# Splitting the first pair's degree sums between two engines, taking the low half of x1 straight from PSUM, and reordering vector-engine work in the pair loop

A Trainium2 kernel in raw Bass, reviewed for correctness before it was run.

## The reference

~~~python
import numpy as np
import jax
import jax.numpy as jnp
def _softmax(x, axis=-1):
    return jax.nn.softmax(x, axis=axis)
def _gelu(x):
    return jax.nn.gelu(x, approximate=True)
def _silu(x):
    return jax.nn.silu(x)
def _sigmoid(x):
    return jax.nn.sigmoid(x)
def _layernorm(x, axis=-1, eps=1e-05):
    m = jnp.mean(x, axis=axis, keepdims=True)
    v = jnp.var(x, axis=axis, keepdims=True)
    return (x - m) / jnp.sqrt(v + eps)
def _scatter_add(tgt, idx, src, axis=0):
    return tgt.at[idx].add(src)
def _segment_sum(src, seg, n):
    return jax.ops.segment_sum(src, seg, n)
kernel_name = 'mk_adj_resnorm_d2_adj_r2_6cdda7'
def setup_inputs(seed: int=0):
    np.random.seed(seed)
    _w = jnp.asarray
    def _rec_inputs():
        import jax
        import jax.numpy as jnp
        _gk = jax.random.key(seed)
        x = -0.0002928 + 1 * jax.random.normal(jax.random.fold_in(_gk, 1), (16, 512, 128), jnp.float32)
        _w = (1.0 + jnp.arange(512, dtype=jnp.float32)) ** (-0.5)
        _w = _w / _w.mean()
        _pij = jnp.clip(0.00390625 * _w[:, None] * _w[None, :], 0.0, 1.0)
        _a = jax.random.uniform(jax.random.fold_in(_gk, 2), (16, 512, 512)) < _pij
        _a = jnp.logical_or(_a, jnp.swapaxes(_a, -1, -2))
        _a = jnp.logical_or(_a, jnp.eye(512, dtype=bool))
        _af = _a.astype(jnp.float32)
        _af = _af * jax.random.uniform(jax.random.fold_in(_gk, 3), (16, 512, 512), jnp.float32, 0.05, 1)
        adj = _af
        return (x, adj)
    x, adj = _rec_inputs()
    def _L0_gnn_setup():
        import jax, jax.numpy as jnp
        import numpy as np
        IN_DIM = 128
        OUT_DIM = 128
        key = jax.random.key(seed)
        k1, k2, k3, k4 = jax.random.split(key, 4)
        B, N = (8, 1024)
        X = jax.random.normal(k1, (B, N, IN_DIM), dtype=jnp.float32)
        adj = jax.random.uniform(k2, (B, N, N), dtype=jnp.float32)
        bound = 1.0 / np.sqrt(IN_DIM)
        W = jax.random.uniform(k3, (OUT_DIM, IN_DIM), minval=-bound, maxval=bound, dtype=jnp.float32)
        b = jax.random.uniform(k4, (OUT_DIM,), minval=-bound, maxval=bound, dtype=jnp.float32)
        return {'X': X, 'adj': adj, 'W': W, 'b': b}
    _L0_gnn_all = _L0_gnn_setup()
    _L0_gnn_in = {k: v for k, v in _L0_gnn_all.items() if k in ('W', 'b')}
    del _L0_gnn_all
    def _L1_gnn_setup():
        import jax, jax.numpy as jnp
        import numpy as np
        from jax import lax
        DIM = 128
        EPS = 1e-05
        def _bn(h, g, b, m, v):
            scale = g / jnp.sqrt(v + EPS)
            return h * scale[None, :, None] + (b - m * scale)[None, :, None]
        def _conv1d(h, w, pad):
            return lax.conv_general_dilated(h, w, window_strides=(1,), padding=[(pad, pad)], dimension_numbers=('NCH', 'OIH', 'NCH'))
        key = jax.random.key(seed)
        ks = jax.random.split(key, 16)
        bs, n, d = (16, 1024, DIM)
        s = 0.05
        return {'x': jax.random.normal(ks[0], (bs, n, d), jnp.float32), 'mask': jnp.ones((bs, n, n), jnp.float32), 'w_se': jax.random.normal(ks[1], (3, d), jnp.float32) * s, 'b_se': jnp.zeros((3,), jnp.float32), 'conv1_w': jax.random.normal(ks[2], (d, d, 1), jnp.float32) * s, 'bn1_g': jnp.ones((d,), jnp.float32), 'bn1_b': jnp.zeros((d,), jnp.float32), 'bn1_m': jnp.zeros((d,), jnp.float32), 'bn1_v': jnp.ones((d,), jnp.float32), 'conv2_w': jax.random.normal(ks[3], (d, d, 17), jnp.float32) * s, 'bn2_g': jnp.ones((d,), jnp.float32), 'bn2_b': jnp.zeros((d,), jnp.float32), 'bn2_m': jnp.zeros((d,), jnp.float32), 'bn2_v': jnp.ones((d,), jnp.float32), 'w_msg': jax.random.normal(ks[4], (d, d), jnp.float32) * s, 'b_msg': jnp.zeros((d,), jnp.float32), 'w_ih': jax.random.normal(ks[5], (3 * d, 2 * d), jnp.float32) * s, 'b_ih': jnp.zeros((3 * d,), jnp.float32), 'w_hh': jax.random.normal(ks[6], (3 * d, d), jnp.float32) * s, 'b_hh': jnp.zeros((3 * d,), jnp.float32)}
    _L1_gnn_all = _L1_gnn_setup()
    _L1_gnn_in = {k: v for k, v in _L1_gnn_all.items() if k in ('w_se', 'b_se', 'conv1_w', 'bn1_g', 'bn1_b', 'bn1_m', 'bn1_v', 'conv2_w', 'bn2_g', 'bn2_b', 'bn2_m', 'bn2_v', 'w_msg', 'b_msg', 'w_ih', 'b_ih', 'w_hh', 'b_hh')}
    del _L1_gnn_all
    return {'x': x, 'adj': adj, 'L0_gnn_W': _L0_gnn_in['W'], 'L0_gnn_b': _L0_gnn_in['b'], 'L1_gnn_w_se': _L1_gnn_in['w_se'], 'L1_gnn_b_se': _L1_gnn_in['b_se'], 'L1_gnn_conv1_w': _L1_gnn_in['conv1_w'], 'L1_gnn_bn1_g': _L1_gnn_in['bn1_g'], 'L1_gnn_bn1_b': _L1_gnn_in['bn1_b'], 'L1_gnn_bn1_m': _L1_gnn_in['bn1_m'], 'L1_gnn_bn1_v': _L1_gnn_in['bn1_v'], 'L1_gnn_conv2_w': _L1_gnn_in['conv2_w'], 'L1_gnn_bn2_g': _L1_gnn_in['bn2_g'], 'L1_gnn_bn2_b': _L1_gnn_in['bn2_b'], 'L1_gnn_bn2_m': _L1_gnn_in['bn2_m'], 'L1_gnn_bn2_v': _L1_gnn_in['bn2_v'], 'L1_gnn_w_msg': _L1_gnn_in['w_msg'], 'L1_gnn_b_msg': _L1_gnn_in['b_msg'], 'L1_gnn_w_ih': _L1_gnn_in['w_ih'], 'L1_gnn_b_ih': _L1_gnn_in['b_ih'], 'L1_gnn_w_hh': _L1_gnn_in['w_hh'], 'L1_gnn_b_hh': _L1_gnn_in['b_hh']}
def reference(x, adj, L0_gnn_W, L0_gnn_b, L1_gnn_w_se, L1_gnn_b_se, L1_gnn_conv1_w, L1_gnn_bn1_g, L1_gnn_bn1_b, L1_gnn_bn1_m, L1_gnn_bn1_v, L1_gnn_conv2_w, L1_gnn_bn2_g, L1_gnn_bn2_b, L1_gnn_bn2_m, L1_gnn_bn2_v, L1_gnn_w_msg, L1_gnn_b_msg, L1_gnn_w_ih, L1_gnn_b_ih, L1_gnn_w_hh, L1_gnn_b_hh):
    import jax
    import jax.numpy as jnp
    def _L0_gnn_ref(X, adj, W, b):
        import jax, jax.numpy as jnp
        import numpy as np
        IN_DIM = 128
        OUT_DIM = 128
        N = adj.shape[-1]
        adj_hat = adj + jnp.eye(N, dtype=adj.dtype)
        d = jnp.sum(adj_hat, axis=-1) ** (-0.5)
        adj_norm = d[..., :, None] * adj_hat * d[..., None, :]
        H = jnp.matmul(adj_norm, X)
        out = jnp.einsum('bnf,of->bno', H, W) + b
        return jax.nn.relu(out)
    def _L1_gnn_ref(x, mask, w_se, b_se, conv1_w, bn1_g, bn1_b, bn1_m, bn1_v, conv2_w, bn2_g, bn2_b, bn2_m, bn2_v, w_msg, b_msg, w_ih, b_ih, w_hh, b_hh):
        import jax, jax.numpy as jnp
        import numpy as np
        from jax import lax
        DIM = 128
        EPS = 1e-05
        def _bn(h, g, b, m, v):
            scale = g / jnp.sqrt(v + EPS)
            return h * scale[None, :, None] + (b - m * scale)[None, :, None]
        def _conv1d(h, w, pad):
            return lax.conv_general_dilated(h, w, window_strides=(1,), padding=[(pad, pad)], dimension_numbers=('NCH', 'OIH', 'NCH'))
        d = x.shape[-1]
        xc = jnp.transpose(x, (0, 2, 1))
        h = _bn(_conv1d(xc, conv1_w, 0), bn1_g, bn1_b, bn1_m, bn1_v)
        h = jax.nn.relu(h)
        h = _bn(_conv1d(h, conv2_w, 8), bn2_g, bn2_b, bn2_m, bn2_v)
        x_conv = jnp.transpose(jax.nn.relu(h + xc), (0, 2, 1))
        s = x @ w_se.T + b_se
        sq = jnp.sum(s * s, axis=-1)
        dist = sq[:, :, None] + sq[:, None, :] - 2.0 * jnp.einsum('bnd,bmd->bnm', s, s)
        A = jnp.exp(-dist) * mask
        msg = jax.nn.relu(x @ w_msg.T + b_msg)
        x_nmp = jnp.einsum('bnm,bmd->bnd', A, msg)
        x_in = jnp.concatenate([x_conv, x_nmp], axis=-1)
        gi = x_in @ w_ih.T + b_ih
        gh = x @ w_hh.T + b_hh
        gi_r, gi_z, gi_n = (gi[..., :d], gi[..., d:2 * d], gi[..., 2 * d:])
        gh_r, gh_z, gh_n = (gh[..., :d], gh[..., d:2 * d], gh[..., 2 * d:])
        r = jax.nn.sigmoid(gi_r + gh_r)
        z = jax.nn.sigmoid(gi_z + gh_z)
        nn_ = jnp.tanh(gi_n + r * gh_n)
        return (1.0 - z) * nn_ + z * x
    x = _layernorm(x + _L0_gnn_ref(x, adj, L0_gnn_W, L0_gnn_b), axis=-1)
    x = _layernorm(x + _L1_gnn_ref(x, adj, L1_gnn_w_se, L1_gnn_b_se, L1_gnn_conv1_w, L1_gnn_bn1_g, L1_gnn_bn1_b, L1_gnn_bn1_m, L1_gnn_bn1_v, L1_gnn_conv2_w, L1_gnn_bn2_g, L1_gnn_bn2_b, L1_gnn_bn2_m, L1_gnn_bn2_v, L1_gnn_w_msg, L1_gnn_b_msg, L1_gnn_w_ih, L1_gnn_b_ih, L1_gnn_w_hh, L1_gnn_b_hh), axis=-1)
    return x
_drawn_inputs = setup_inputs
def setup_inputs(seed=0):
    import zlib
    import numpy as np
    out = dict(_drawn_inputs(seed))
    spreads = {'L1_gnn_b_se': (0.0, 0.8),
     'L1_gnn_bn1_g': (1.0, 0.6),
     'L1_gnn_bn1_b': (0.0, 0.416),
     'L1_gnn_bn1_m': (0.0, 0.378),
     'L1_gnn_bn1_v': (1.0, 0.6),
     'L1_gnn_bn2_g': (1.0, 0.578),
     'L1_gnn_bn2_b': (0.0, 0.744),
     'L1_gnn_bn2_m': (0.0, 0.574),
     'L1_gnn_bn2_v': (1.0, 0.6),
     'L1_gnn_b_msg': (0.0, 0.605),
     'L1_gnn_b_ih': (0.0, 0.27),
     'L1_gnn_b_hh': (0.0, 0.398)}
    factors = {}
    for name, (base, spread) in spreads.items():
        noise = np.random.default_rng([zlib.crc32(name.encode()), seed]).standard_normal(out[name].shape)
        drawn = base * np.exp(spread * noise) if base else spread * noise
        out[name] = jnp.asarray(drawn.astype(out[name].dtype))
    for name, factor in factors.items():
        out[name] = (out[name] * factor).astype(out[name].dtype)
    return out
~~~

## The kernel before

This version passed the check below.

Parts that the change does not touch are left out, as marked.

~~~python
from contextlib import ExitStack
import concourse.bass as bass
from concourse import mybir
FP32 = mybir.dt.float32
FP32R = mybir.dt.float32r
ACT = mybir.ActivationFunctionType
ALU = mybir.AluOpType
G, N, D, TAPS, SE = 16, 512, 128, 17, 3
P = 128
NB = N // P
PAIRS = G // 2
HALO = TAPS // 2
TAP_GROUPS = -(-TAPS // 3)
PRODUCTS = (TAP_GROUPS,) * 3 + (TAPS // 3,)
PADDED = N + 2 * HALO + 2
WIN = N + 2 * HALO
EPS = 1e-5
COLUMNS = {"wmsgT": D, "wseT": SE, "coef": 8, "bih": 3, "bhh": 3, "bn": 8}
DIST_ROWS = 8 * SE
def distance_factors():
    import numpy as np
    hi, lo, minus = (1, 0, 0), (-1, 1, 0), (0, 0, -1)
# ... lines 23 to 35 left out
def gnn_kernel(nc, t, out):
    ctx = ExitStack()
    with ctx:
        def sb(name, shape, dt=FP32):
            return ctx.enter_context(nc.sbuf_tensor(name, shape, dt))
        def sem(name):
            return ctx.enter_context(nc.semaphore(name))
# ... lines 43 to 65 left out
        adjT = two("adjT", [P, NB, N])
        adjN = sb("adjN", [P, NB, N])
        xT = two("xT", [P, N])
        xN = two("xN", [P, NB, D])
        deg = two("deg", [P, NB])
        dinv = two("dinv", [P, NB])
        yd = outN = two("yd", [P, NB, D])
# ... lines 73 to 79 left out
        x1l_pair = [sb(f"x1l_{par}", [P, 2, N], FP32R) for par in range(2)]
        x1T = [[v[:, s] for s in range(2)] for v in x1T_pair]
        x1h = [[v[:, s] for s in range(2)] for v in x1h_pair]
        x1l = [[v[:, s] for s in range(2)] for v in x1l_pair]
        hT = two("hT", [P, PADDED])
        diff2, sum1, diff1 = two("diff2", [P, WIN]), two("sum1", [P, WIN]), two("diff1", [P, WIN])
# ... lines 86 to 101 left out
        e1 = e2 = y1 = [gate_tiles[:, 2, s] for s in range(2)]
        early = em_both[:].rearrange("p s b n -> p (s b n)")
        w2 = early[:, 0:3 * TAP_GROUPS * D].rearrange("p (k o) -> p k o", o=D)
        at = 3 * TAP_GROUPS * D
        w2_plus = early[:, at:at + TAP_GROUPS * D].rearrange("p (k o) -> p k o", o=D)
        early = gate_tiles[:].rearrange("p a s n -> p (a s n)")
        staged = early[:, 0:10 * D]
        wih = early[:, 0:6 * D].rearrange("p (k o) -> p k o", k=2)
        whh, w1 = early[:, 6 * D:9 * D], early[:, 9 * D:10 * D]
        w2_minus = early[:, 10 * D:16 * D].rearrange("p (k o) -> p k o", o=D)
        ps = ctx.enter_context(nc.psum_tensor("ps", [P, 8, N], FP32))
        X1_BANK, MSG_BANK, Y1_BANK, ADJ_BANK, Y_BANK = (4, 5), (4, 5), (6, 3), (4, 5), (4, 5)
        CONV1_BANK, EMBED_BANK, GATHER_BANK = 6, 7, (6, 7)
        GATE_R, GATE_Z, GATE_HN, GATE_IN = range(4)
        def bank(i):
            return ps[:, i, :]
        first_in, columns_in, staged_in, taps_in = sem("first_in"), sem("columns_in"), sem("staged_in"), sem("taps_in")
        b0_in, bmsg_in, bse_in = sem("b0_in"), sem("bmsg_in"), sem("bse_in")
        wse_ok, taps_step, w_hi, w_lo = sem("wse_ok"), sem("taps_step"), sem("w_hi"), sem("w_lo")
        fold_ok, fold_step = sem("fold_ok"), sem("fold_step")
        half_ok, fold_var, fold_pow = sem("half_ok"), sem("fold_var"), sem("fold_pow")
        halo_ok, bse_zero, tap_zero = sem("halo_ok"), sem("bse_zero"), sem("tap_zero")
        adjN_in = sem("adjN_in")
        adjT_in = [sem(f"adjT_in{s}") for s in range(2)]
        xT_in = [sem(f"xT_in{s}") for s in range(2)]
        xN_in = [sem(f"xN_in{s}") for s in range(2)]
        out_stored = [sem(f"out_stored{s}") for s in range(2)]
        deg_ok, deg1_ok, dinv_ok, y_mm, yd_ok, l0_mm, z1_ok, z2_ok, z3_ok, y0_ok = (sem(x) for x in (
            "deg_ok deg1_ok dinv_ok y_mm yd_ok l0_mm z1_ok z2_ok z3_ok y0_ok").split())
        mv_ok, var_ok, rstd_ok, shift_ok, x1N_ok = (sem(x) for x in "mv_ok var_ok rstd_ok shift_ok x1N_ok".split())
        x1_mm, x1T_ok, x1h_ok, x1l_ok, c1_mm, h_ok, s_mm, sqr_ok, slin_ok, msg_mm, mb_ok, msg_ok = (sem(x) for x in (
            "x1_mm x1T_ok x1h_ok x1l_ok c1_mm h_ok s_mm sqr_ok slin_ok msg_mm mb_ok msg_ok").split())
        diff2_ok, diff2h_ok, diff2l_ok, sum1_ok, sum1h_ok, sum1l_ok, diff1_ok, diff1h_ok, diff1l_ok = (sem(x) for x in (
            "diff2_ok diff2h_ok diff2l_ok sum1_ok sum1h_ok sum1l_ok diff1_ok diff1h_ok diff1l_ok").split())
        su_ok, suh_ok, suR_ok, suL_ok, dR_ok, dL_ok, dist_mm, exp_ok, em_ok, nm_mm, nmh_ok, nml_ok = (sem(x) for x in (
            "su_ok suh_ok suR_ok suL_ok dR_ok dL_ok dist_mm exp_ok em_ok nm_mm nmh_ok nml_ok").split())
        c2_mm, gc_step, xch_ok, xc_ok, xcl_ok = (sem(x) for x in "c2_mm gc_step xch_ok xc_ok xcl_ok".split())
        r_mm, z_mm, hn_mm, in_mm, tr_ok, tz_ok, tr1_ok, q1_ok, q2_ok, n_ok, e1_ok, e2_ok, e3_ok, y1_ok, y1_mm = (
            sem(x) for x in "r_mm z_mm hn_mm in_mm tr_ok tz_ok tr1_ok q1_ok q2_ok n_ok e1_ok e2_ok e3_ok y1_ok y1_mm".split())
        mv1_ok, var1_ok, rstd1_ok, shift1_ok, out_ok = (sem(x) for x in "mv1_ok var1_ok rstd1_ok shift1_ok out_ok".split())
        w2_halves = [[v[:, sum(PRODUCTS[:i]):sum(PRODUCTS[:i + 1]), :] for v in (w2h, w2l)] for i in range(4)]
        weight_halves = [
# ... lines 144 to 149 left out
        def pair_loop(eng, body):
# ... lines 151 to 154 left out
            body(PAIRS - 1, 1, last=True)
        @block.sync
        def _(sync):
            def load_features(pair, s, reuse):
                g = bass.ds(pair * 2 + s, 1)
                if reuse:
                    sync.wait_ge(y_mm, after(pair - 1, s))
                sync.dma_start(xT[s][:], t["xT"][g].rearrange("a p n -> p (a n)")).then_inc(xT_in[s], 16)
            def load_nodes(pair, s, reuse):
                g = bass.ds(pair * 2 + s, 1)
                if reuse:
                    sync.wait_ge(y0_ok, after(pair - 1, s))
                sync.dma_start(xN[s][:], t["xN"][g].rearrange("a (b p) n -> p (a b) n", p=P)).then_inc(xN_in[s], 16)
            def load_degrees(pair, s, reuse):
                if reuse:
                    sync.wait_ge(deg_ok, pair * 2 + s)
                sync.dma_start(adjN[:], t["adjN"][bass.ds(pair * 2 + s, 1)].rearrange("a (b p) n -> p (a b) n", p=P)).then_inc(adjN_in, 16)
            def load_edges(pair, s, reuse):
                if reuse:
                    sync.wait_ge(em_ok, after(pair - 1, s))
                sync.dma_start(adjT[s][:], t["adjT"][bass.ds(pair * 2 + s, 1)].rearrange("a (b p) n -> p (a b) n", p=P)).then_inc(adjT_in[s], 16)
            def store(pair, s):
                sync.wait_ge(out_ok, after(pair, s))
                sync.dma_start(out[bass.ds(pair * 2 + s, 1)].rearrange("a (b p) d -> p (a b) d", p=P), outN[s][:]).then_inc(out_stored[s], 16)
            def body(pair, par, first=False, last=False):
                if not last:
                    load_degrees(pair + 1, 0, True)
                    for s in range(2):
                        load_features(pair + 1, s, True)
                        load_nodes(pair + 1, s, True)
                    load_degrees(pair + 1, 1, True)
                if not first:
                    store(pair - 1, 0)
                    store(pair - 1, 1)
                if not last:
                    load_edges(pair + 1, 0, True)
                    load_edges(pair + 1, 1, True)
            sync.dma_start(first_weights[:], t["first_weights"]).then_inc(first_in, 16)
            load_degrees(0, 0, False)
            load_features(0, 0, False)
            load_edges(0, 0, False)
            load_features(0, 1, False)
            load_degrees(0, 1, True)
            sync.dma_start(columns[:], t["columns"]).then_inc(columns_in, 16)
            sync.dma_start(b0_rep[:], t["b0"].partition_broadcast(P)).then_inc(b0_in, 16)
            load_nodes(0, 0, False)
            load_edges(0, 1, False)
            sync.dma_start(staged, t["staged"]).then_inc(staged_in, 16)
            sync.wait_ge(bse_zero, 1)
            sync.dma_start(bse_col[0:DIST_ROWS, :], t["bse"]).then_inc(bse_in, 16)
            load_nodes(0, 1, False)
            sync.dma_start(w2[:, 0:TAPS, :], t["w2T"]).then_inc(taps_in, 16)
            sync.dma_start(bmsg_rep[:], t["bmsg"].partition_broadcast(P)).then_inc(bmsg_in, 16)
            pair_loop(sync, body)
            for s in range(2):
                store(PAIRS - 1, s)
            for s in range(2):
                sync.wait_ge(out_stored[s], 16 * PAIRS)
        @block.tensor
        def _(pe):
            def split3(o, wh, wl, parts, start, stop):
                nc.tensor.matmul(o, wh, parts[0], start=start, stop=False)
                nc.tensor.matmul(o, wh, parts[1], start=False, stop=False)
# ... lines 218 to 232 left out
            def transpose_x1(pair, s):
                pe.wait_ge(x1N_ok, after(pair, s))
                for b in range(NB):
                    mm = nc.tensor.transpose(bank(X1_BANK[s])[:, b * P:(b + 1) * P], x1N[s][:, b, :], ident)
                mm.then_inc(x1_mm, 1)
            def x1_products(pair, par, s, first):
                xs = (x1h[par][s], x1l[par][s])
                pe.wait_ge(x1h_ok, after(pair, s))
                pe.wait_ge(x1l_ok, after(pair, s))
                if s == 0 and not first:
                    pe.wait_ge(nml_ok, after(pair - 1, 1))
# ... lines 244 to 251 left out
            def messages(pair, par, s):
                pe.wait_ge(x1T_ok, after(pair, s))
                for b in range(NB):
                    mm = nc.tensor.matmul(bank(MSG_BANK[s])[:, b * D:(b + 1) * D], x1T[par][s][:, b * P:(b + 1) * P], wmsgT,
                                          start=True, stop=True)
                mm.then_inc(msg_mm, 1)
# ... lines 258 to 300 left out
            def gate(pair, par, s, g):
# ... lines 302 to 306 left out
                if s == 1:
                    pe.wait_ge((tr_ok, tz_ok)[g], after(pair, 0))
                split3(bank(g), whhh[:, cols(g)], whhl[:, cols(g)], (x1h[par][s], x1l[par][s]), True, False)
                split3(bank(g), wihh[:, 0, cols(g)], wihl[:, 0, cols(g)], (xch[s][:], xcl[s][:]), False, False)
                split3(bank(g), wihh[:, 1, cols(g)], wihl[:, 1, cols(g)], (nmh[s][:], nml[s][:]), False, True).then_inc((r_mm, z_mm)[g], 1)
            def gates_n(pair, par, s):
                if s == 1:
                    pe.wait_ge(q1_ok, after(pair, 0))
                split3(bank(GATE_HN), whhh[:, cols(2)], whhl[:, cols(2)], (x1h[par][s], x1l[par][s]), True, True).then_inc(hn_mm, 1)
                if s == 1:
                    pe.wait_ge(q2_ok, after(pair, 0))
# ... lines 318 to 367 left out
            for s in range(2):
                first_layer_in(0, s)
                first_layer_adj(0, s)
            transpose_x1(0, 0)
            pe.wait_ge(w_hi, X1_WEIGHTS)
            pe.wait_ge(w_lo, X1_WEIGHTS)
            pe.wait_ge(columns_in, 16)
            x1_products(0, 0, 0, True)
            transpose_x1(0, 1)
            messages(0, 0, 0)
            x1_products(0, 0, 1, True)
            messages(0, 0, 1)
            pair_loop(pe, body)
            transpose_y1(PAIRS - 1, 1)
        @block.scalar
        def _(act):
            def scaled_blocks(out_, src, rs, sh):
                for b in range(NB):
                    i = nc.scalar.activation(out_[:, b, :], src[:, b, :], ACT.Identity, bias=sh[:, b:b + 1], scale=rs[:, b:b + 1])
                return i
            def degree(pair, s):
                act.wait_ge(adjN_in, (pair * 2 + (s + 1)) * 16)
                for b in range(NB):
                    i = nc.scalar.activation(adjN[:, b, :], adjN[:, b, :], ACT.Copy, accum_out=deg[s][:, b:b + 1])
                i.then_inc(deg_ok, 1)
            def weights_hi(start, stop):
                for dst, src, factor in weight_halves[start:stop]:
                    nc.scalar.activation(dst[0], src, ACT.Copy, scale=factor).then_inc(w_hi, 1)
            def x1_norm(pair, s):
                act.wait_ge(shift_ok, after(pair, s))
                scaled_blocks(x1N[s], y0[s], rstd[s], shift[s]).then_inc(x1N_ok, 1)
            def x1_out(pair, par, s, reuse):
                act.wait_ge(x1_mm, after(pair, s))
                if reuse:
                    act.wait_ge(y1_ok, after(pair - 2, s))
                nc.scalar.activation(x1T[par][s], bank(X1_BANK[s]), ACT.Copy).then_inc(x1T_ok, 1)
                nc.scalar.activation(x1h[par][s], bank(X1_BANK[s]), ACT.Copy).then_inc(x1h_ok, 1)
            def conv1_out(pair, s, first):
                act.wait_ge(c1_mm, after(pair, s))
                if not first:
                    act.wait_ge(sum1_ok, after(pair - 1, s))
                    act.wait_ge(diff1_ok, after(pair - 1, s))
                    act.wait_ge(diff2_ok, after(pair - 1, s))
                nc.scalar.activation(hT[s][:, HALO:HALO + N], bank(CONV1_BANK), ACT.Relu, bias=bn_fac[:, 1:2],
                                     scale=bn_fac[:, 0:1]).then_inc(h_ok, 1)
            def window_hi(pair, s, src, dst, src_ok, dst_ok, first):
                act.wait_ge(src_ok, after(pair, s))
                if not first:
                    act.wait_ge(c2_mm, of_pair(pair - 1, 3, 4))
                nc.scalar.activation(dst[:, s].rearrange("p e i -> p i e"), src.rearrange("p (i e) -> p i e", e=2),
                                     ACT.Copy).then_inc(dst_ok, 1)
            def embed_out(pair, s, first):
                act.wait_ge(s_mm, after(pair, s))
                if not first:
                    act.wait_ge(dL_ok, after(pair - 1, s))
                nc.scalar.activation(sqr[s][:], bank(EMBED_BANK), ACT.Square, bias=bse_col[:, 0:1]).then_inc(sqr_ok, 1)
                nc.scalar.activation(slin[s][:], bank(EMBED_BANK), ACT.Identity, bias=bse_lin[:, 0:1], scale=coef[:, 1:2]).then_inc(slin_ok, 1)
# ... lines 425 to 446 left out
            def gather_out(pair, s):
                act.wait_ge(nm_mm, after(pair, s))
                nc.scalar.activation(nmh[s][:], bank(GATHER_BANK[s]), ACT.Copy).then_inc(nmh_ok, 1)
            def gate_r_out(pair, s, first):
                act.wait_ge(r_mm, after(pair, s))
# ... lines 452 to 460 left out
            def body(pair, par, first=False, last=False):
                if not last:
                    degree(pair + 1, 0)
                if not first:
                    out_norm(pair - 1, 0, False)
# ... lines 466 to 470 left out
                if not last:
                    degree(pair + 1, 1)
                conv2_out(pair, 0, first)
                conv2_out(pair, 1, first)
# ... lines 475 to 482 left out
                    x1_norm(pair + 1, 1)
                new_state(pair, 0)
                if not last:
                    conv1_out(pair + 1, 0, False)
                    x1_out(pair + 1, 1 - par, 1, not first)
                    embed_out(pair + 1, 0, False)
                    window_hi(pair + 1, 0, diff2[0][:], diff2h, diff2_ok, diff2h_ok, False)
                gate_r_out(pair, 1, first)
                if not last:
                    conv1_out(pair + 1, 1, False)
                    embed_out(pair + 1, 1, False)
                    window_hi(pair + 1, 1, diff2[1][:], diff2h, diff2_ok, diff2h_ok, False)
                    message_out(pair + 1, 0)
                gate_z_out(pair, 1)
                if not last:
                    window_hi(pair + 1, 0, sum1[0][:], sum1h, sum1_ok, sum1h_ok, False)
                    window_hi(pair + 1, 0, diff1[0][:], diff1h, diff1_ok, diff1h_ok, False)
                    window_hi(pair + 1, 1, sum1[1][:], sum1h, sum1_ok, sum1h_ok, False)
                    window_hi(pair + 1, 1, diff1[1][:], diff1h, diff1_ok, diff1h_ok, False)
                new_state(pair, 1)
            degree(0, 0)
            degree(0, 1)
            act.wait_ge(staged_in, 16)
            act.wait_ge(wse_ok, 1)
            weights_hi(0, X1_WEIGHTS)
            x1_norm(0, 0)
            x1_out(0, 0, 0, False)
            x1_norm(0, 1)
            act.wait_ge(fold_ok, 1)
            act.wait_ge(halo_ok, 2)
            act.wait_ge(bse_in, 16)
            conv1_out(0, 0, True)
            embed_out(0, 0, True)
            x1_out(0, 0, 1, False)
            act.wait_ge(taps_in, 16)
            act.wait_ge(tap_zero, 1)
            weights_hi(X1_WEIGHTS, X1_WEIGHTS + 1)
            window_hi(0, 0, diff2[0][:], diff2h, diff2_ok, diff2h_ok, True)
            conv1_out(0, 1, True)
            embed_out(0, 1, True)
            window_hi(0, 1, diff2[1][:], diff2h, diff2_ok, diff2h_ok, True)
            message_out(0, 0)
# ... lines 525 to 534 left out
        def _(dve):
            def blocks(x):
                return x.rearrange("p (b d) -> p b d", b=NB)
            def norm(pair, s, src, m, st, rs, sh, mv_ok, var_ok, rstd_ok, shift_ok):
# ... lines 539 to 544 left out
                dve.wait_ge(mv_ok, after(pair, s))
                nc.vector.tensor_scalar(rs[s][:], m[s][:, :, 1], EPS, None, ALU.add).then_inc(var_ok, 1)
            def norm_shift(pair, s, m, rs, sh, rstd_ok, shift_ok):
                dve.wait_ge(rstd_ok, after(pair, s))
                nc.vector.scalar_tensor_tensor(sh[s][:], m[s][:, :, 0], -1.0, rs[s][:], ALU.mult, ALU.mult).then_inc(shift_ok, 1)
            def degree(pair, s):
                dve.wait_ge(deg_ok, after(pair, s))
                nc.vector.tensor_scalar(deg[s][:], deg[s][:], 1.0, None, ALU.add).then_inc(deg1_ok, 1)
            def scale_in(pair, s, reuse):
                dve.wait_ge(dinv_ok, after(pair, s))
                dve.wait_ge(y_mm, after(pair, s))
                if reuse:
                    dve.wait_ge(out_stored[s], loaded(pair - 2))
                nc.vector.tensor_tensor(yd[s][:], blocks(bank(Y_BANK[s])), dinv[s][:].unsqueeze(2).to_broadcast([P, NB, D]),
                                        ALU.mult).then_inc(yd_ok, 1)
            def first_layer_out(pair, s):
                dve.wait_ge(l0_mm, after(pair, s))
                nc.vector.tensor_tensor(z1[s][:], blocks(bank(ADJ_BANK[s])), yd[s][:], ALU.add).then_inc(z1_ok, 1)
            def first_layer_sum(pair, s):
                dve.wait_ge(z3_ok, after(pair, s))
                dve.wait_ge(xN_in[s], loaded(pair))
                nc.vector.scalar_tensor_tensor(y0[s][:].rearrange("p b d -> p (b d)"), z3[s][:].rearrange("p b d -> p (b d)"), 0.0,
                                               xN[s][:].rearrange("p b d -> p (b d)"), ALU.max, ALU.add).then_inc(y0_ok, 1)
            def first_layer_norm(pair, s):
                dve.wait_ge(y0_ok, after(pair, s))
                norm(pair, s, y0[s], mv, stats, rstd, shift, mv_ok, var_ok, rstd_ok, shift_ok)
            def x1_lo(pair, par, s):
                dve.wait_ge(x1h_ok, after(pair, s))
                dve.wait_ge(x1T_ok, after(pair, s))
                nc.vector.tensor_tensor(x1l[par][s], x1T[par][s], x1h[par][s].bitcast(FP32), ALU.subtract).then_inc(x1l_ok, 1)
            def window_diff2(pair, s):
                dve.wait_ge(h_ok, after(pair, s))
                nc.vector.tensor_tensor(diff2[s][:], hT[s][:, 0:WIN], hT[s][:, 2:WIN + 2], ALU.subtract).then_inc(diff2_ok, 1)
            def window_lo(pair, s, src, hi, lo, hi_ok, lo_ok):
                dve.wait_ge(hi_ok, after(pair, s))
                nc.vector.tensor_tensor(lo[:, s].rearrange("p e i -> p i e"), src.rearrange("p (i e) -> p i e", e=2),
                                        hi[:, s].bitcast(FP32).rearrange("p e i -> p i e"), ALU.subtract).then_inc(lo_ok, 1)
            def dist_rows(pair, s):
                dve.wait_ge(sqr_ok, after(pair, s))
                dve.wait_ge(slin_ok, after(pair, s))
                nc.vector.scalar_tensor_tensor(su[s][:], sqr[s][:], coef[:, 0:1], slin[s][:], ALU.mult, ALU.add).then_inc(su_ok, 1)
                dve.wait_ge(su_ok, after(pair, s))
                nc.vector.tensor_copy(suh[:], su[s][:]).then_inc(suh_ok, 1)
                nc.vector.tensor_scalar(suR[s][:], su[s][:], coef[:, 3:4], coef[:, 4:5], ALU.mult, ALU.add).then_inc(suR_ok, 1)
                nc.vector.tensor_scalar(suL[s][:], su[s][:], coef[:, 6:7], coef[:, 7:8], ALU.mult, ALU.add).then_inc(suL_ok, 1)
            def dist_operands(pair, s):
                dve.wait_ge(suh_ok, after(pair, s))
                dve.wait_ge(suR_ok, after(pair, s))
                nc.vector.scalar_tensor_tensor(dR[s][:], suh[:].bitcast(FP32), coef[:, 2:3], suR[s][:], ALU.mult, ALU.add).then_inc(dR_ok, 1)
                dve.wait_ge(suL_ok, after(pair, s))
                nc.vector.scalar_tensor_tensor(dL[s][:], suh[:].bitcast(FP32), coef[:, 5:6], suL[s][:], ALU.mult, ALU.add).then_inc(dL_ok, 1)
            def message_out(pair, s, first):
                dve.wait_ge(msg_mm, after(pair, s))
                if not first:
                    dve.wait_ge(nm_mm, after(pair - 1, s))
                nc.vector.tensor_tensor(mb_[s][:], blocks(bank(MSG_BANK[s])), bmsg_rep[:].unsqueeze(1).to_broadcast([P, NB, D]),
                                        ALU.add).then_inc(mb_ok, 1)
            def mask(pair, s):
                dve.wait_ge(exp_ok, after(pair, s))
# ... lines 604 to 606 left out
            def combine(pair, par, step, first):
# ... lines 608 to 615 left out
                nc.vector.scalar_tensor_tensor(half(gc_pair[:], odd), bank(product).rearrange("p (s t) -> p s t", s=2), factor,
                                               half(added, odd), ALU.mult, ALU.add).then_inc(gc_step, 1)
            def xc_lo(pair, s):
                dve.wait_ge(xc_ok, after(pair, s))
                dve.wait_ge(xch_ok, after(pair, s))
                nc.vector.tensor_tensor(xcl[s][:], xcT[s], xch[s][:].bitcast(FP32), ALU.subtract).then_inc(xcl_ok, 1)
            def nm_lo(pair, s):
                dve.wait_ge(nmh_ok, after(pair, s))
                nc.vector.tensor_tensor(nml[s][:], bank(GATHER_BANK[s]), nmh[s][:].bitcast(FP32), ALU.subtract).then_inc(nml_ok, 1)
            def gate_r_out(pair, s):
                dve.wait_ge(tr_ok, after(pair, s))
                nc.vector.tensor_scalar(tr1[s], tr[s], 1.0, 0.5, ALU.add, ALU.mult).then_inc(tr1_ok, 1)
            def new_state_in(pair, s):
                dve.wait_ge(tr1_ok, after(pair, s))
                dve.wait_ge(hn_mm, after(pair, s))
                nc.vector.scalar_tensor_tensor(q1[s], bank(GATE_HN), bhh[:, 2:3], tr1[s], ALU.add, ALU.mult).then_inc(q1_ok, 1)
                dve.wait_ge(q1_ok, after(pair, s))
                dve.wait_ge(in_mm, after(pair, s))
                nc.vector.tensor_tensor(q2[s], bank(GATE_IN), q1[s], ALU.add).then_inc(q2_ok, 1)
            def state_out(pair, s):
                dve.wait_ge(e1_ok, after(pair, s))
                nc.vector.scalar_tensor_tensor(e2[s], tz[s], 1.0, e1[s], ALU.add, ALU.mult).then_inc(e2_ok, 1)
                dve.wait_ge(e2_ok, after(pair, s))
                dve.wait_ge(e3_ok, after(pair, s))
                nc.vector.scalar_tensor_tensor(y1[s], e2[s], 0.5, e3[s], ALU.mult, ALU.add).then_inc(y1_ok, 1)
            def second_norm(pair, s):
                dve.wait_ge(y1_mm, after(pair, s))
                norm(pair, s, blocks(bank(Y1_BANK[s])), mv1, stats1, rstd1, shift1, mv1_ok, var1_ok, rstd1_ok, shift1_ok)
            def second_shift(pair, s):
                norm_shift(pair, s, mv1, rstd1, shift1, rstd1_ok, shift1_ok)
            def first_shift(pair, s):
                norm_shift(pair, s, mv, rstd, shift, rstd_ok, shift_ok)
            def body(pair, par, first=False, last=False):
                if not first:
                    second_norm(pair - 1, 0)
                dist_operands(pair, 0)
                if not first:
                    second_shift(pair - 1, 0)
                    state_out(pair - 1, 1)
                message_out(pair, 1, first)
                dist_rows(pair, 1)
                if not first:
                    second_norm(pair - 1, 1)
                dist_operands(pair, 1)
                if not first:
                    second_shift(pair - 1, 1)
                combine(pair, par, 0, first)
                combine(pair, par, 1, first)
                if not last:
                    degree(pair + 1, 0)
                mask(pair, 0)
                combine(pair, par, 2, first)
                combine(pair, par, 3, first)
                combine(pair, par, 4, first)
                mask(pair, 1)
                combine(pair, par, 5, first)
                if not last:
                    scale_in(pair + 1, 0, not first)
                    degree(pair + 1, 1)
                xc_lo(pair, 0)
                xc_lo(pair, 1)
                if not last:
                    scale_in(pair + 1, 1, not first)
                nm_lo(pair, 0)
                if not last:
                    first_layer_out(pair + 1, 0)
                    first_layer_sum(pair + 1, 0)
                    first_layer_out(pair + 1, 1)
                    first_layer_norm(pair + 1, 0)
                    first_shift(pair + 1, 0)
                nm_lo(pair, 1)
                if not last:
                    first_layer_sum(pair + 1, 1)
                    first_layer_norm(pair + 1, 1)
                gate_r_out(pair, 0)
                if not last:
                    x1_lo(pair + 1, 1 - par, 0)
                    first_shift(pair + 1, 1)
                new_state_in(pair, 0)
                if not last:
                    x1_lo(pair + 1, 1 - par, 1)
                    window_diff2(pair + 1, 0)
                state_out(pair, 0)
                if not last:
                    message_out(pair + 1, 0, False)
                    window_lo(pair + 1, 0, diff2[0][:], diff2h, diff2l, diff2h_ok, diff2l_ok)
                    window_diff2(pair + 1, 1)
                    dist_rows(pair + 1, 0)
                    window_lo(pair + 1, 1, diff2[1][:], diff2h, diff2l, diff2h_ok, diff2l_ok)
                gate_r_out(pair, 1)
                if not last:
                    window_lo(pair + 1, 0, sum1[0][:], sum1h, sum1l, sum1h_ok, sum1l_ok)
                new_state_in(pair, 1)
                if not last:
                    window_lo(pair + 1, 1, sum1[1][:], sum1h, sum1l, sum1h_ok, sum1l_ok)
            bn4 = bn.rearrange("p (l k) -> p k l", l=2)
            fac = bn_fac[:].rearrange("p (l k) -> p k l", l=2)
            def small_weights():
                dve.wait_ge(columns_in, 16)
                nc.vector.tensor_copy(wse_rep[:, 0:DIST_ROWS].rearrange("p (a b) -> p a b", b=SE),
                                      wseT.unsqueeze(1).to_broadcast([P, DIST_ROWS // SE, SE])).then_inc(wse_ok, 1)
                nc.vector.tensor_scalar(bn_tmp[:, 0:2], bn4[:, 3, :], EPS, None, ALU.add).then_inc(fold_var, 1)
                nc.vector.tensor_tensor(gbias2[:, 0:2], bih[:, 0:2], bhh[:, 0:2], ALU.add).then_inc(fold_step, 1)
            def small_weights_folded():
                dve.wait_ge(fold_step, 1)
                nc.vector.tensor_scalar(gbias[:, 0:2], gbias2[:, 0:2], 0.5, None, ALU.mult).then_inc(fold_step, 1)
                dve.wait_ge(fold_pow, 1)
                nc.vector.tensor_tensor(fac[:, 0, :], bn4[:, 0, :], bn_tmp[:, 0:2], ALU.mult).then_inc(fold_step, 1)
                dve.wait_ge(fold_step, 3)
                nc.vector.tensor_tensor(bn_tmp[:, 2:4], bn4[:, 2, :], fac[:, 0, :], ALU.mult).then_inc(fold_step, 1)
                nc.vector.tensor_scalar(bn_minus[:], bn_fac[:, 2:3], -1.0, None, ALU.mult).then_inc(fold_step, 1)
                dve.wait_ge(fold_step, 5)
                nc.vector.tensor_tensor(fac[:, 1, :], bn4[:, 1, :], bn_tmp[:, 2:4], ALU.subtract).then_inc(fold_step, 1)
                dve.wait_ge(bse_in, 16)
                nc.vector.tensor_tensor(bse_lin[:], bse_col[:], coef[:, 1:2], ALU.mult).then_inc(fold_ok, 1)
            def tap_sums():
                dve.wait_ge(taps_in, 16)
                dve.wait_ge(tap_zero, 1)
                nc.vector.tensor_tensor(w2_plus, w2[:, 0::3, :], w2[:, 2::3, :], ALU.add).then_inc(taps_step, 1)
                dve.wait_ge(taps_step, 1)
                nc.vector.tensor_tensor(w2_minus, w2_plus, w2[:, 1::3, :], ALU.subtract).then_inc(taps_step, 1)
                dve.wait_ge(taps_step, 2)
                nc.vector.tensor_tensor(w2_plus, w2_plus, w2[:, 1::3, :], ALU.add).then_inc(taps_step, 1)
            def weights_lo(start, stop):
                for i, ((hi, lo), whole, factor) in enumerate(weight_halves[start:stop]):
                    dve.wait_ge(w_hi, start + i + 1)
                    nc.vector.scalar_tensor_tensor(lo, whole, factor, hi.bitcast(FP32), ALU.mult, ALU.subtract).then_inc(w_lo, 1)
            nc.vector.memset(wse_rep[:], 0.0)
            degree(0, 0)
            scale_in(0, 0, False)
            degree(0, 1)
            first_layer_out(0, 0)
            scale_in(0, 1, False)
            small_weights()
            first_layer_sum(0, 0)
            first_layer_norm(0, 0)
            first_layer_out(0, 1)
            small_weights_folded()
            first_shift(0, 0)
            weights_lo(0, X1_WEIGHTS)
            first_layer_sum(0, 1)
            first_layer_norm(0, 1)
            x1_lo(0, 0, 0)
            first_shift(0, 1)
            tap_sums()
            window_diff2(0, 0)
            x1_lo(0, 0, 1)
            weights_lo(X1_WEIGHTS, X1_WEIGHTS + 1)
            dve.wait_ge(bmsg_in, 16)
            message_out(0, 0, True)
            window_lo(0, 0, diff2[0][:], diff2h, diff2l, diff2h_ok, diff2l_ok)
# ... lines 767 to 772 left out
            pair_loop(dve, body)
            second_norm(PAIRS - 1, 0)
            state_out(PAIRS - 1, 1)
            second_shift(PAIRS - 1, 0)
            second_norm(PAIRS - 1, 1)
            second_shift(PAIRS - 1, 1)
        @block.gpsimd
        def _(pool):
# ... lines 781 to 783 left out
            def degrees(pair, s):
                pool.wait_ge(deg1_ok, after(pair, s))
                nc.gpsimd.tensor_tensor(dinv[s][:], deg[s][:], neg_half[:], ALU.pow).then_inc(dinv_ok, 1)
            def first_layer_scale(pair, s):
                pool.wait_ge(z1_ok, after(pair, s))
                nc.gpsimd.tensor_tensor(z2[s][:], z1[s][:], dinv[s][:].unsqueeze(2).to_broadcast([P, NB, D]), ALU.mult).then_inc(z2_ok, 1)
            def first_layer_bias(pair, s):
                pool.wait_ge(z2_ok, after(pair, s))
                nc.gpsimd.tensor_tensor(z3[s][:], z2[s][:], b0_rep[:].unsqueeze(1).to_broadcast([P, NB, D]), ALU.add).then_inc(z3_ok, 1)
            def first_rsqrt(pair, s):
                rsqrt(rstd[s][:], (var_ok, after(pair, s)), rstd_ok)
            def second_rsqrt(pair, s):
                rsqrt(rstd1[s][:], (var1_ok, after(pair, s)), rstd1_ok)
            def windows(pair, s, kind, first):
                pool.wait_ge(h_ok, after(pair, s))
                if kind == "sum1":
                    if not first:
                        pool.wait_ge(sum1l_ok, after(pair - 1, s))
                    nc.gpsimd.tensor_tensor(sum1[s][:], hT[s][:, 0:WIN], hT[s][:, 1:WIN + 1], ALU.add).then_inc(sum1_ok, 1)
                else:
                    nc.gpsimd.tensor_tensor(diff1[s][:], hT[s][:, 1:WIN + 1], hT[s][:, 0:WIN], ALU.subtract).then_inc(diff1_ok, 1)
            def diff1_lo(pair, s):
                pool.wait_ge(diff1h_ok, after(pair, s))
                nc.gpsimd.tensor_tensor(diff1l[:, s].rearrange("p e i -> p i e"), diff1[s][:].rearrange("p (i e) -> p i e", e=2),
                                        diff1h[:, s].bitcast(FP32).rearrange("p e i -> p i e"), ALU.subtract).then_inc(diff1l_ok, 1)
            def state_minus(pair, s, par):
                pool.wait_ge(n_ok, after(pair, s))
                nc.gpsimd.tensor_tensor(e1[s], x1T[par][s], nT[s], ALU.subtract).then_inc(e1_ok, 1)
            def state_plus(pair, s, par):
                pool.wait_ge(e1_ok, after(pair, s))
                nc.gpsimd.tensor_tensor(e3[s], x1T[par][s], nT[s], ALU.add).then_inc(e3_ok, 1)
            def body(pair, par, first=False, last=False):
                diff1_lo(pair, 0)
# ... lines 817 to 865 left out
def kernel(**inputs):
# ... lines 867 to 870 left out
    L = {k[len("L1_gnn_"):]: v for k, v in a.items() if k.startswith("L1_gnn_")}
    arrays = {
        "adjN": a["adj"], "adjT": a["adj"].transpose(0, 2, 1), "xN": a["x"], "xT": a["x"].transpose(0, 2, 1),
        "first_weights": np.concatenate([a["L0_gnn_W"].T, np.eye(P, dtype=np.float32)], axis=1),
        "columns": np.concatenate([
# ... lines 876 to 879 left out
        "bse": np.tile(L["b_se"], DIST_ROWS // SE)[:, None],
# ... lines 881 to 883 left out
    t = {k[3:]: nc.dram_tensor(k, v.shape, mybir.dt.from_np(v.dtype), kind="ExternalInput").ap() for k, v in arrays.items()}
    out = nc.dram_tensor("out", (G, N, D), FP32, kind="ExternalOutput").ap()
# ... lines 886 to 889 left out
~~~

## The change

The change shortens the start-up and the critical path of each pair. For the first pair, the row sums of `adjN` are shared: ScalarE sums blocks 0 and 1, and VectorE sums blocks 2 and 3 with one `tensor_reduce`. `x1h` is now evacuated before `x1T`, and `x1_lo` subtracts it directly from the PSUM bank, so the x1 products no longer wait for the full-precision copy. Some VectorE steps (`second_norm`, `second_shift`, `x1_lo`) move earlier so that the engines waiting on them start sooner.

~~~diff
--- before.py
+++ after.py
@@ -118,8 +118,9 @@
         first_in, columns_in, staged_in, taps_in = sem("first_in"), sem("columns_in"), sem("staged_in"), sem("taps_in")
         b0_in, bmsg_in, bse_in = sem("b0_in"), sem("bmsg_in"), sem("bse_in")
         wse_ok, taps_step, w_hi, w_lo = sem("wse_ok"), sem("taps_step"), sem("w_hi"), sem("w_lo")
         fold_ok, fold_step = sem("fold_ok"), sem("fold_step")
+        half_deg_ok = sem("half_deg_ok")
         half_ok, fold_var, fold_pow = sem("half_ok"), sem("fold_var"), sem("fold_pow")
         halo_ok, bse_zero, tap_zero = sem("halo_ok"), sem("bse_zero"), sem("tap_zero")
         adjN_in = sem("adjN_in")
         adjT_in = [sem(f"adjT_in{s}") for s in range(2)]
@@ -193,8 +194,9 @@
             load_degrees(0, 0, False)
             load_features(0, 0, False)
             load_edges(0, 0, False)
             load_features(0, 1, False)
+            sync.wait_ge(half_deg_ok, 1)
             load_degrees(0, 1, True)
             sync.dma_start(columns[:], t["columns"]).then_inc(columns_in, 16)
             sync.dma_start(b0_rep[:], t["b0"].partition_broadcast(P)).then_inc(b0_in, 16)
             load_nodes(0, 0, False)
@@ -384,11 +386,11 @@
             def scaled_blocks(out_, src, rs, sh):
                 for b in range(NB):
                     i = nc.scalar.activation(out_[:, b, :], src[:, b, :], ACT.Identity, bias=sh[:, b:b + 1], scale=rs[:, b:b + 1])
                 return i
-            def degree(pair, s):
+            def degree(pair, s, count=NB):
                 act.wait_ge(adjN_in, (pair * 2 + (s + 1)) * 16)
-                for b in range(NB):
+                for b in range(count):
                     i = nc.scalar.activation(adjN[:, b, :], adjN[:, b, :], ACT.Copy, accum_out=deg[s][:, b:b + 1])
                 i.then_inc(deg_ok, 1)
             def weights_hi(start, stop):
                 for dst, src, factor in weight_halves[start:stop]:
@@ -399,10 +401,10 @@
             def x1_out(pair, par, s, reuse):
                 act.wait_ge(x1_mm, after(pair, s))
                 if reuse:
                     act.wait_ge(y1_ok, after(pair - 2, s))
+                nc.scalar.activation(x1h[par][s], bank(X1_BANK[s]), ACT.Copy).then_inc(x1h_ok, 1)
                 nc.scalar.activation(x1T[par][s], bank(X1_BANK[s]), ACT.Copy).then_inc(x1T_ok, 1)
-                nc.scalar.activation(x1h[par][s], bank(X1_BANK[s]), ACT.Copy).then_inc(x1h_ok, 1)
             def conv1_out(pair, s, first):
                 act.wait_ge(c1_mm, after(pair, s))
                 if not first:
                     act.wait_ge(sum1_ok, after(pair - 1, s))
@@ -499,10 +501,10 @@
                     window_hi(pair + 1, 0, diff1[0][:], diff1h, diff1_ok, diff1h_ok, False)
                     window_hi(pair + 1, 1, sum1[1][:], sum1h, sum1_ok, sum1h_ok, False)
                     window_hi(pair + 1, 1, diff1[1][:], diff1h, diff1_ok, diff1h_ok, False)
                 new_state(pair, 1)
-            degree(0, 0)
-            degree(0, 1)
+            for s in range(2):
+                degree(0, s, NB // 2)
             act.wait_ge(staged_in, 16)
             act.wait_ge(wse_ok, 1)
             weights_hi(0, X1_WEIGHTS)
             x1_norm(0, 0)
@@ -569,10 +571,9 @@
                 dve.wait_ge(y0_ok, after(pair, s))
                 norm(pair, s, y0[s], mv, stats, rstd, shift, mv_ok, var_ok, rstd_ok, shift_ok)
             def x1_lo(pair, par, s):
                 dve.wait_ge(x1h_ok, after(pair, s))
-                dve.wait_ge(x1T_ok, after(pair, s))
-                nc.vector.tensor_tensor(x1l[par][s], x1T[par][s], x1h[par][s].bitcast(FP32), ALU.subtract).then_inc(x1l_ok, 1)
+                nc.vector.tensor_tensor(x1l[par][s], bank(X1_BANK[s]), x1h[par][s].bitcast(FP32), ALU.subtract).then_inc(x1l_ok, 1)
             def window_diff2(pair, s):
                 dve.wait_ge(h_ok, after(pair, s))
                 nc.vector.tensor_tensor(diff2[s][:], hT[s][:, 0:WIN], hT[s][:, 2:WIN + 2], ALU.subtract).then_inc(diff2_ok, 1)
             def window_lo(pair, s, src, hi, lo, hi_ok, lo_ok):
@@ -652,14 +653,14 @@
                 if not first:
                     second_shift(pair - 1, 0)
                     state_out(pair - 1, 1)
                 message_out(pair, 1, first)
+                if not first:
+                    second_norm(pair - 1, 1)
                 dist_rows(pair, 1)
                 if not first:
-                    second_norm(pair - 1, 1)
+                    second_shift(pair - 1, 1)
                 dist_operands(pair, 1)
-                if not first:
-                    second_shift(pair - 1, 1)
                 combine(pair, par, 0, first)
                 combine(pair, par, 1, first)
                 if not last:
                     degree(pair + 1, 0)
@@ -686,11 +687,12 @@
                 nm_lo(pair, 1)
                 if not last:
                     first_layer_sum(pair + 1, 1)
                     first_layer_norm(pair + 1, 1)
+                if not last:
+                    x1_lo(pair + 1, 1 - par, 0)
                 gate_r_out(pair, 0)
                 if not last:
-                    x1_lo(pair + 1, 1 - par, 0)
                     first_shift(pair + 1, 1)
                 new_state_in(pair, 0)
                 if not last:
                     x1_lo(pair + 1, 1 - par, 1)
@@ -739,12 +741,17 @@
             def weights_lo(start, stop):
                 for i, ((hi, lo), whole, factor) in enumerate(weight_halves[start:stop]):
                     dve.wait_ge(w_hi, start + i + 1)
                     nc.vector.scalar_tensor_tensor(lo, whole, factor, hi.bitcast(FP32), ALU.mult, ALU.subtract).then_inc(w_lo, 1)
+            def first_degree(s):
+                dve.wait_ge(adjN_in, (s + 1) * 16)
+                nc.vector.tensor_reduce(deg[s][:, NB // 2:NB], adjN[:, NB // 2:NB, :], mybir.AxisListType.X, ALU.add).then_inc(half_deg_ok, 1)
+                dve.wait_ge(half_deg_ok, s + 1)
+                degree(0, s)
             nc.vector.memset(wse_rep[:], 0.0)
-            degree(0, 0)
+            first_degree(0)
             scale_in(0, 0, False)
-            degree(0, 1)
+            first_degree(1)
             first_layer_out(0, 0)
             scale_in(0, 1, False)
             small_weights()
             first_layer_sum(0, 0)
~~~

## The check

The check is the build for the chip, then a run in the instruction-level simulator with its race detector on. The run must end, and the outputs must be finite and agree with the reference within bounds. The ways it can end:

A. it passes
B. a data race: two accesses to the same memory (SBUF, PSUM or DRAM) that nothing orders, a PSUM bank conflict among them
C. a semaphore race: a wait that different increments can meet, or an increment or clear that is not ordered with a wait and can change what the wait sees
D. deadlock or hang: instructions wait on each other for ever, whether the build finds the cycle, the simulator stops, or the run times out
E. NaN or inf turns up in an output or on the way
F. wrong values: finite, but they differ from the reference by more than the check allows
G. a read of memory that was never written or still holds another tile's data, or an access out of bounds
H. the build refuses the kernel: no space, an operand or instruction that the hardware rules do not allow, or a check of the builder such as low-precision accumulation
I. the chip stops the program with an error

## The review, before the run

**`adjN` at start-up (least trusted).** It is a single buffer, filled by the DMAs (0,0), (0,1), (1,0) and so on. ScalarE was its only reader, so `sync.wait_ge(deg_ok, pair * 2 + s)` protected every refill. In pair 0 VectorE now also reads it, in `tensor_reduce(deg[s][:, NB // 2:NB], adjN[:, NB // 2:NB, :], ...)`.

- Refill (0,1) waits for `half_deg_ok >= 1` and `deg_ok >= 1`. Both readers of (0,0) are done, so this is safe.
- Refill (1,0) is the first instruction of SyncE's `body(0, first=True)` and waits only for `deg_ok >= 2`. That value comes from ScalarE's `degree(0, 1, NB // 2)`, which needs only `adjN_in >= 32` and covers blocks 0 and 1.
- VectorE's reduce of (0,1) raises `half_deg_ok` to 2, but SyncE never waits for 2. On VectorE this reduce sits behind `scale_in(0, 0, False)`, which waits for `dinv_ok` and `y_mm`.
- Between the two refills SyncE's only other wait is `bse_zero`. It probably follows an early memset on GpSimd, in lines not shown. It would order the refill only if that memset came after GpSimd's `degrees(0, 1)`.

So the DMA write of `adjN[:, 2:4, :]` and the VectorE read of the same bytes are unordered. Queue delay probably keeps them apart in time, but no semaphore does. Later pairs are summed wholly on ScalarE and are safe.

**Banks 4 and 5 (`X1_BANK`), second suspicion.** ScalarE reads the bank twice: into `x1h` (raising `x1h_ok`), then into `x1T`. `x1_lo` now waits only for `x1h_ok` and reads the same bank, so the `x1T` read and the VectorE read can coincide. The Trainium skill's PSUM page counts ScalarE-read against VectorE-read on one bank and quadrant as a collision. Whether the simulator flags two reads is uncertain. The old code read `x1T` from SBUF after both copies.

**Overwriting those banks.** `messages` writes the same bank. In the start-up code it follows `x1_products`, which waits for `x1h_ok` and `x1l_ok`, and it waits for `x1T_ok` itself. All three reads precede the write. The loop order on PE is not shown. The old version needed the same order, because its `x1T_ok` fired before the `x1h` read.

**Reuse of `x1h`, `x1l` and `x1T`.** ScalarE's wait for `y1_ok` at pair-2 still precedes both copies, and `x1l` inherits it through `x1h_ok`. Safe.

**Counts.** `half_deg_ok` gets two increments in all, and the waits are for 1 (SyncE) and for 1 and 2 (VectorE). `deg_ok` still rises once per (pair, s). No wait is unreachable.

**`deg` tiles.** ScalarE writes columns 0:2 and VectorE 2:4. `first_degree` waits for its own reduce and then, in `degree`, for `deg_ok` before adding 1. All four columns are written and ordered. ScalarE's in-place copy touches only blocks 0 and 1, disjoint from the reduce.

**Deadlock from reordering.**
- `x1_lo(pair + 1, ..., 0)` now precedes `gate_r_out(pair, 0)`. The visible consumer of `tr1_ok` is `new_state_in`, so the `x1h` chain should not need it.
- `second_norm(pair - 1, 1)` still follows `state_out(pair - 1, 1)`, which feeds its transpose.
- Moving it ahead of `dist_rows(pair, 1)` delays only `suh`, `suR` and `suL`, whose visible readers are on VectorE.
- `second_shift` before `dist_operands` needs only the GpSimd rsqrt.

No cycle is visible.

**`suh`.** The single buffer keeps its order: operands of s=0, then rows of s=1.

**Shapes, dtypes and numerics.** The reduce takes [P,2,512] to [P,2]. `x1_lo` has one PSUM input and one SBUF input, both [P,512]. The PSUM value equals its fp32 copy, so the low half is unchanged. Summation order in the degrees changes only at rounding level. The positional arguments of `tensor_reduce` carry a small build risk.

Chances: A 14%, B 77%, C 2%, D 2%, E 0.5%, F 1%, G 0.5%, H 2.5%, I 0.5%.
Forecast: B.

## The result

The version failed with a data race.

~~~text
RaceCondition: Single-core race (core 0)
WRITE(adjN) without proper synchronization with prior op READ(adjN) which is DVE instruction #5, but this WRITE is only synchronized with DVE instructions through #2. The current op is SDMA packets on HWDGE queue of SP (qSPDynamicHW) engines 0,1,2,3,4,5,6,7,8,9,10,11,12,13,14,15 (#15 on engine 0).
Prior Instruction I-1886 : DVE TensorReduce wait:S[adjN_in]>=32 out=[dt.float32@deg1_set+2:[[4, 128], [1, 2]]] in=[dt.float32@adjN_set+1024:[[2048, 128], [512, 2], [1, 512]]] op=AluOpType.add axis=AxisListType.X  update:S[half_deg_ok]++1
Current Instruction I-71 :  SP DMACopy wait:S[deg_ok]>=2 out=[dt.float32@adjN_set:[[2048, 128], [512, 4], [1, 512]]] in=[dt.float32@in_adjN_set+524288:[[512, 128], [65536, 4], [1, 512]]] queue=qSPDynamicHW mode=Copy oob_is_err=True cce_op=AluOpType.bypass single_packet=False ant_dge_precooked=True  update:S[adjN_in]+=16
~~~

## The repair

A later version passed the same check. Against the failing version:

~~~diff
--- before.py
+++ after.py
@@ -162,19 +162,19 @@
                     sync.wait_ge(y_mm, after(pair - 1, s))
                 sync.dma_start(xT[s][:], t["xT"][g].rearrange("a p n -> p (a n)")).then_inc(xT_in[s], 16)
             def load_nodes(pair, s, reuse):
                 g = bass.ds(pair * 2 + s, 1)
                 if reuse:
                     sync.wait_ge(y0_ok, after(pair - 1, s))
                 sync.dma_start(xN[s][:], t["xN"][g].rearrange("a (b p) n -> p (a b) n", p=P)).then_inc(xN_in[s], 16)
             def load_degrees(pair, s, reuse):
                 if reuse:
-                    sync.wait_ge(deg_ok, pair * 2 + s)
+                    sync.wait_ge(deg1_ok, pair * 2 + s)
                 sync.dma_start(adjN[:], t["adjN"][bass.ds(pair * 2 + s, 1)].rearrange("a (b p) n -> p (a b) n", p=P)).then_inc(adjN_in, 16)
             def load_edges(pair, s, reuse):
                 if reuse:
                     sync.wait_ge(em_ok, after(pair - 1, s))
                 sync.dma_start(adjT[s][:], t["adjT"][bass.ds(pair * 2 + s, 1)].rearrange("a (b p) n -> p (a b) n", p=P)).then_inc(adjT_in[s], 16)
             def store(pair, s):
                 sync.wait_ge(out_ok, after(pair, s))
                 sync.dma_start(out[bass.ds(pair * 2 + s, 1)].rearrange("a (b p) d -> p (a b) d", p=P), outN[s][:]).then_inc(out_stored[s], 16)
             def body(pair, par, first=False, last=False):
@@ -189,19 +189,18 @@
                     store(pair - 1, 1)
                 if not last:
                     load_edges(pair + 1, 0, True)
                     load_edges(pair + 1, 1, True)
             sync.dma_start(first_weights[:], t["first_weights"]).then_inc(first_in, 16)
             load_degrees(0, 0, False)
             load_features(0, 0, False)
             load_edges(0, 0, False)
             load_features(0, 1, False)
-            sync.wait_ge(half_deg_ok, 1)
             load_degrees(0, 1, True)
             sync.dma_start(columns[:], t["columns"]).then_inc(columns_in, 16)
             sync.dma_start(b0_rep[:], t["b0"].partition_broadcast(P)).then_inc(b0_in, 16)
             load_nodes(0, 0, False)
             load_edges(0, 1, False)
             sync.dma_start(staged, t["staged"]).then_inc(staged_in, 16)
             sync.wait_ge(bse_zero, 1)
             sync.dma_start(bse_col[0:DIST_ROWS, :], t["bse"]).then_inc(bse_in, 16)
             load_nodes(0, 1, False)
@@ -396,20 +395,20 @@
                 for dst, src, factor in weight_halves[start:stop]:
                     nc.scalar.activation(dst[0], src, ACT.Copy, scale=factor).then_inc(w_hi, 1)
             def x1_norm(pair, s):
                 act.wait_ge(shift_ok, after(pair, s))
                 scaled_blocks(x1N[s], y0[s], rstd[s], shift[s]).then_inc(x1N_ok, 1)
             def x1_out(pair, par, s, reuse):
                 act.wait_ge(x1_mm, after(pair, s))
                 if reuse:
                     act.wait_ge(y1_ok, after(pair - 2, s))
+                nc.scalar.activation(x1T[par][s], bank(X1_BANK[s]), ACT.Copy).then_inc(x1T_ok, 1)
                 nc.scalar.activation(x1h[par][s], bank(X1_BANK[s]), ACT.Copy).then_inc(x1h_ok, 1)
-                nc.scalar.activation(x1T[par][s], bank(X1_BANK[s]), ACT.Copy).then_inc(x1T_ok, 1)
             def conv1_out(pair, s, first):
                 act.wait_ge(c1_mm, after(pair, s))
                 if not first:
                     act.wait_ge(sum1_ok, after(pair - 1, s))
                     act.wait_ge(diff1_ok, after(pair - 1, s))
                     act.wait_ge(diff2_ok, after(pair - 1, s))
                 nc.scalar.activation(hT[s][:, HALO:HALO + N], bank(CONV1_BANK), ACT.Relu, bias=bn_fac[:, 1:2],
                                      scale=bn_fac[:, 0:1]).then_inc(h_ok, 1)
             def window_hi(pair, s, src, dst, src_ok, dst_ok, first):
@@ -566,19 +565,20 @@
                 dve.wait_ge(z3_ok, after(pair, s))
                 dve.wait_ge(xN_in[s], loaded(pair))
                 nc.vector.scalar_tensor_tensor(y0[s][:].rearrange("p b d -> p (b d)"), z3[s][:].rearrange("p b d -> p (b d)"), 0.0,
                                                xN[s][:].rearrange("p b d -> p (b d)"), ALU.max, ALU.add).then_inc(y0_ok, 1)
             def first_layer_norm(pair, s):
                 dve.wait_ge(y0_ok, after(pair, s))
                 norm(pair, s, y0[s], mv, stats, rstd, shift, mv_ok, var_ok, rstd_ok, shift_ok)
             def x1_lo(pair, par, s):
                 dve.wait_ge(x1h_ok, after(pair, s))
-                nc.vector.tensor_tensor(x1l[par][s], bank(X1_BANK[s]), x1h[par][s].bitcast(FP32), ALU.subtract).then_inc(x1l_ok, 1)
+                dve.wait_ge(x1T_ok, after(pair, s))
+                nc.vector.tensor_tensor(x1l[par][s], x1T[par][s], x1h[par][s].bitcast(FP32), ALU.subtract).then_inc(x1l_ok, 1)
             def window_diff2(pair, s):
                 dve.wait_ge(h_ok, after(pair, s))
                 nc.vector.tensor_tensor(diff2[s][:], hT[s][:, 0:WIN], hT[s][:, 2:WIN + 2], ALU.subtract).then_inc(diff2_ok, 1)
             def window_lo(pair, s, src, hi, lo, hi_ok, lo_ok):
                 dve.wait_ge(hi_ok, after(pair, s))
                 nc.vector.tensor_tensor(lo[:, s].rearrange("p e i -> p i e"), src.rearrange("p (i e) -> p i e", e=2),
                                         hi[:, s].bitcast(FP32).rearrange("p e i -> p i e"), ALU.subtract).then_inc(lo_ok, 1)
             def dist_rows(pair, s):
                 dve.wait_ge(sqr_ok, after(pair, s))
~~~

## Which parts matter

Each of these was run through the same check:

- the repair without its part at lines 198 to 198 (from `sync.wait_ge(half_deg_ok, 1)`) of the failing version: passed the check
- the repair without its part at lines 405 to 406 (from `nc.scalar.activation(x1h[par][s], bank(X1_BANK[s]), ACT.Copy).then_inc`) of the failing version: passed the check
- the repair without its part at lines 575 to 575 (from `nc.vector.tensor_tensor(x1l[par][s], bank(X1_BANK[s]), x1h[par][s].bit`) of the failing version: passed the check
- only the part of the repair at lines 171 to 171 (from `sync.wait_ge(deg_ok, pair * 2 + s)`) of the failing version: failed with a data race ("PsumBankConflict: PSUM bank conflict (core 0): DVE READ(ps) and the earlier Activation READ(ps) both use PSUM bank 4, partitions 0-31, and nothing orders them: the earlier instruction is Activation instruction #12 and engine DVE is only synchronized with Activation instructions through #11. Two engines may not access one 2048-byte PSUM bank within the same 32-partition quadrant at the same time, reads included and whether or not their bytes overlap (here partitions 0-127 on Activation and 0-127 on DVE): the bank is one single-ported RAM per partition and")
- only the part of the repair at lines 198 to 198 (from `sync.wait_ge(half_deg_ok, 1)`) of the failing version: failed with a data race, as before
- only the part of the repair at lines 405 to 406 (from `nc.scalar.activation(x1h[par][s], bank(X1_BANK[s]), ACT.Copy).then_inc`) of the failing version: failed with a data race, as before

## Why

**The fault.** `adjN` is one buffer, refilled once per graph. Before the change ScalarE's `degree` was its only reader in the printed lines, so `sync.wait_ge(deg_ok, pair * 2 + s)` in `load_degrees` was a full release. The change gave pair 0 a second reader: `first_degree` on VectorE reduces `adjN[:, NB // 2:NB, :]`. ScalarE's share shrank to `degree(0, s, NB // 2)`. For pair 0, `deg_ok` then reports only ScalarE's half of the buffer.

**How the message arises.**
- The source offset is 524288 = 2 · 512 · 512, so the write loads graph 2, that is pair 1, s = 0. It waits for `deg_ok` >= 1·2 + 0 = 2.
- The reader waits for `adjN_in` >= 32 = (1 + 1)·16, so it is `first_degree(1)`. It starts at element 1024 = 2 · 512, which is block 2. The write covers all four blocks.
- VectorE's start-up order is memset #1, reduce for s = 0 #2, add-one #3, `scale_in` #4, reduce for s = 1 #5. SyncE learns of #2 from `sync.wait_ge(half_deg_ok, 1)` and of nothing later. That is the message's "only synchronized with DVE instructions through #2", against a read at #5.

The author's extra wait covered the refill for (0, 1). No line covered the refill for (1, 0).

**What removes it.** Line 171 now waits for `deg1_ok`. VectorE raises `deg1_ok` in `degree`, after `dve.wait_ge(half_deg_ok, s + 1)` and after its own `deg_ok` wait. One count therefore covers both readers, for the (0, 1) and (1, 0) refills alike. For later pairs it still implies that ScalarE has finished. This is a real ordering, not a silenced check. With line 171 alone, the `adjN` report no longer comes first.

**A second fault lay behind it.** The run with only line 171 stops on bank 4: "DVE READ(ps) and the earlier Activation READ(ps)". The changed `x1_out` reads the bank into `x1h` first and into `x1T` second. The changed `x1_lo` waits only for `x1h_ok` before it reads the same bank. The report has VectorE synchronized through #11 and the conflicting read at #12. That fits `x1h` followed directly by `x1T`.

Two parts of the repair each close it:
- Lines 405 to 406 put `x1T` first, so `x1h_ok` comes from ScalarE's last read of the bank in `x1_out`. The repair without line 575 passed, with VectorE still reading the bank.
- Line 575 makes `x1_lo` wait for `x1T_ok` and read `x1T` from SBUF. The repair without lines 405 to 406 passed.

With line 171 in place, one of the two is needed. Applying both is more than the check requires.

**What has nothing to do with it.** Removing `sync.wait_ge(half_deg_ok, 1)` at line 198 is tidying once line 171 waits for `deg1_ok`, which covers the same read: the repair that keeps it passed, and removing it alone failed as before. The split of the degree sums and the reordered `second_norm`, `second_shift` and early `x1_lo` all remain in the passing version.

**Not settled.** The repair without line 171 was not run. Lines 405 to 406 alone failed as before, which agrees with line 171 being needed. Line 171 plus only lines 405 to 406, or plus only line 575, with line 198 kept, was not run. A `half_deg_ok` wait for 2 before the (1, 0) refill, as a substitute for line 171, was not run either.

## On a chip

Yes, it could: by the code, if the refill lands before or during the VectorE reduce, the row sums of graph 1 mix two graphs, though no run shows whether the timing would let that happen. The second fault could do harm as well, if the two reads overlap in time: the Trainium skill's PSUM page says that a ScalarE read and a VectorE read of one bank and quadrant at the same time raise an error and mostly return wrong data.

## The review in hindsight

The review was right, and named the write and the read that the tool reported. The deciding step was to treat each refill of `adjN` separately: "SyncE never waits for 2". It had closed (0, 1) with `half_deg_ok` >= 1, and then asked what (1, 0) knows about VectorE.

Its doubt over `bse_zero` was fair, since the setter is not printed. The message settles it: that wait brought no knowledge of VectorE beyond #2.

Two small flaws remain. "Queue delay probably keeps them apart in time" rests on nothing measured. "Whether the simulator flags two reads is uncertain" left the bank 4 conflict open. The run with only line 171 shows that two reads are flagged, and the review already had the hardware rule in hand.

## What to carry to other kernels

When a second engine starts to read a buffer, go through every later overwrite of it and check that each one waits on semaphores that together cover both readers. Guarding the first refill does not guard the next. If one semaphore is to be the single release, check that it is raised by an instruction whose increment shows every read on its own engine complete (for example the last read itself, a later compute instruction or a drain) and whose engine has by then waited for every reader on another engine to complete. When an engine is moved to read a PSUM bank directly, check that every access to that bank within the same 32-partition quadrant by another engine, reads included, is ordered before or after the new read, because two reads conflict too.
